# A change to a kernel

A Trainium2 kernel in raw Bass. Each change is traced through the code before it is run; then its result is given, and at the end why.

## The inputs

The reference program's inputs, by name, type and shape:

~~~text
L0_attn_x: float32 [16, 512, 128]
L0_attn_Wq: float32 [128, 128]
L0_attn_Wk: float32 [128, 128]
L0_attn_Wv: float32 [128, 128]
L0_attn_Wproj: float32 [128, 128]
L0_attn_lambda_q1: float32 [4]
L0_attn_lambda_k1: float32 [4]
L0_attn_lambda_q2: float32 [4]
L0_attn_lambda_k2: float32 [4]
L0_ffn_ln1_w: float32 [128]
L0_ffn_ln2_w: float32 [128]
L0_ffn_Wq: float32 [128, 128]
L0_ffn_Wk: float32 [128, 32]
L0_ffn_Wv: float32 [128, 32]
L0_ffn_Wo: float32 [128, 128]
L0_ffn_Wr: float32 [128, 8]
L0_ffn_Wg: float32 [8, 128, 256]
L0_ffn_Wu: float32 [8, 128, 256]
L0_ffn_Wd: float32 [8, 256, 128]
L1_attn_Wq: float32 [8, 128, 128]
L1_attn_bq: float32 [8, 128]
L1_attn_Wk: float32 [8, 128, 128]
L1_attn_bk: float32 [8, 128]
L1_attn_Wv: float32 [8, 128, 128]
L1_attn_bv: float32 [8, 128]
L1_attn_Wo: float32 [8, 128, 128]
L1_attn_bo: float32 [8, 128]
L1_attn_ln1_s: float32 [8, 128]
L1_attn_ln1_b: float32 [8, 128]
L1_attn_W1: float32 [8, 128, 512]
L1_attn_b1: float32 [8, 512]
L1_attn_W2: float32 [8, 512, 128]
L1_attn_b2: float32 [8, 128]
L1_attn_ln2_s: float32 [8, 128]
L1_attn_ln2_b: float32 [8, 128]
L1_ffn_fast_b: float32 [16, 16]
L1_ffn_w_fc: float32 [512, 128]
L1_ffn_w_proj: float32 [128, 512]
L1_ffn_u: float32 [512, 16]
L1_ffn_v: float32 [16, 128]
L1_ffn_gate: float32 []
~~~

## The kernel

This version passes the check below. Parts that the changes do not touch are left out, as marked.

~~~python
from contextlib import ExitStack
import concourse.bass as bass
from concourse import mybir
F32 = mybir.dt.float32
BF16 = mybir.dt.bfloat16
F32R = mybir.dt.float32r
ALU = mybir.AluOpType
ACT = mybir.ActivationFunctionType
AX = mybir.AxisListType
P = 128
SEQ = 512
NT = SEQ // P
# ... lines 13 to 34 left out
def grouped_attention(nc, C, XT, H, G, T, R, NB):
# ... lines 36 to 48 left out
    with ExitStack() as ctx:
        def sb(name, shape, dt=F32):
            return ctx.enter_context(nc.sbuf_tensor("ga_" + name, shape, dt))
        def sem(name):
            own.append(nc.alloc_semaphore(name="ga_" + name))
            return own[-1]
# ... lines 55 to 104 left out
        xn_ready = sem("xn_ready")
        h_ready = sem("h_ready")
        xT_filled = sem("xT_filled")
# ... lines 108 to 162 left out
        def exists(c):
            return 0 <= c < NB
# ... lines 165 to 170 left out
        def pe_program(pe):
# ... lines 172 to 175 left out
            def turn_x(c):
                bank_free()
                pe.wait_ge(xn_ready, c)
                for t in range(NT):
                    last = pe.transpose(M[:, t * P:(t + 1) * P], xn[:, t, :], C["ident"][:, :])
                last.then_inc(xT_filled, 1)
                taken[0] = (xT_copied, c)
# ... lines 183 to 209 left out
            def turn_max(c):
                bank_free()
                pe.wait_ge(shift_ready, c + 1)
                for t in range(NT):
                    last = pe.transpose(Mb[0:48, t * P:(t + 1) * P],
                                        mp[:, ROWS_AT[t], :, :, :].rearrange("p i j h -> p (i j h)"),
                                        C["identb"][:, :])
                last.then_inc(m_turned, 1)
                taken[0] = (mT_copied, c + 1)
# ... lines 219 to 333 left out
            def weigh(n, tiles):
                for j in tiles:
# ... lines 336 to 348 left out
            turn_x(1)
            scan(2)
            project_q(1)
            project_qs(1)
            project_kk(1)
            for b in range(-1, NB + 1):
                p, c, c2, c3, r = b - 1, b + 1, b + 2, b + 3, b - 2
                for s in range(8):
                    n = 8 * b + s + 1
                    m = 8 * b + s + 1 + AHEAD
                    group = 4 * b + s // 2 - 1
                    attending, scanning = 0 <= n < 8 * NB, 0 <= m < 8 * NB and b > -2
                    weighing = 0 <= group < 4 * NB
                    if attending:
                        score(n, 0)
                    if scanning:
                        max_scores(m, 0)
                    if attending:
                        score(n, 1)
                    if s == 0 and exists(p):
                        turn_o(p, 2)
                    if s == 1 and exists(r):
                        turn_h(r)
                    if s == 2 and exists(p):
                        turn_o(p, 3)
                    if s == 3 and exists(p):
# ... lines 375 to 382 stand in the diff
                        project_qs(c3)
                    if weighing and s % 2 == 0:
                        pe.wait_ge(probs, 6 * group + 6)
                        if group:
                            pe.wait_ge(o_copied, group)
                        weigh(group, FIRST[0])
                    if weighing and s % 2 == 1:
                        weigh(group, SECOND[0])
                    if scanning:
                        max_scores(m, 1)
                    if attending:
                        score(n, 2)
                    if scanning:
                        max_scores(m, 2)
                    if s == 0 and exists(c2):
                        sum_k(c2)
                    if s == 1 and exists(r):
                        route(r)
                    if s == 2 and exists(c2):
                        project_v(c2)
                    if s == 3 and exists(r):
# ... lines 404 to 411 stand in the diff
                        project_kk(c3)
                    if weighing and s % 2 == 0:
                        weigh(group, FIRST[1])
                    if weighing and s % 2 == 1:
                        weigh(group, SECOND[1]).then_inc(av_ready, 1)
        def act_program(act):
            def copy_xT(c):
                act.wait_ge(xT_filled, c)
                if c > 1:
                    act.wait_ge(v_filled, c - 1)
                act.activation(xnT[:, :], M[:, :], ACT.Copy).then_inc(xT_copied, 1)
            def copy_v(c):
                act.wait_ge(v_filled, c)
                if c >= BUF:
                    act.wait_ge(av_ready, 4 * (c - BUF + 1))
                else:
                    act.wait_ge(zeroed, 1)
                act.activation(V[c % BUF][:, :, :, 0:VD].rearrange("p t h d -> p (t h) d"),
                               M[:, 0:P].rearrange("p (a d) -> p a d", d=VD), ACT.Copy
                               ).then_inc(v_taken, 1)
            def copy_sum(c):
                act.wait_ge(k_summed, c)
                if c > 1:
                    act.wait_ge(k_split, c - 1)
                act.activation(restK[:, :], M[0:KV * HD, :], ACT.Copy).then_inc(sum_copied, 1)
            def copy_max(c):
                act.wait_ge(m_turned, c + 1)
                if c:
                    act.wait_ge(m_stored, 16 * c)
                act.activation(mT[:, :], Mb[0:48, 0:SEQ], ACT.Copy).then_inc(mT_copied, 1)
# ... lines 442 to 486 left out
            def ratios(r):
                act.wait_ge(gap_ready, r + 1)
                if r >= 2:
                    act.wait_ge(scattered[r % 2], 16 * 2 * NT * (r // 2))
                act.activation(ratio[:, r % 2, :], gap[:, r % 2, :], ACT.Exp).then_inc(ratio_ready, 1)
            act.preload_act_table_set("natural_log_exp_and_others")
            copy_xT(1)
            for b in range(-1, NB + 1):
                p, c, c2, c3, r = b - 1, b + 1, b + 2, b + 3, b - 2
                for s in range(8):
                    n = 8 * b + s + 1
                    attending = 0 <= n < 8 * NB
                    if s == 0 and exists(p):
                        copy_o(p, 2)
                    if s == 2 and exists(p):
                        copy_o(p, 3)
                    if s == 4 and exists(b):
                        copy_o(b, 0)
                    if s == 6 and exists(b):
                        copy_o(b, 1)
                    if attending:
                        exponentials(n, 0)
                    if s == 1 and exists(r):
# ... lines 510 to 517 stand in the diff
                    if s == 0 and exists(c2):
                        copy_sum(c2)
                    if s == 2 and exists(c2):
# ... lines 521 to 528 stand in the diff
            def scales(c):
                pool.wait_ge(stats_ready, c)
                pool.tensor_tensor(rstd[:, 0, :], mv[:, c % 2, :, 1], C["ln_eps"][:, :], ALU.add)
                pool.drain()
                pool.tensor_tensor(rstd[:, 0, :], rstd[:, 0, :], C["half"][:, 0:NT], ALU.pow)
                pool.drain()
                pool.tensor_tensor(rstd[:, 1, :], mv[:, c % 2, :, 1], rstd[:, 0, :], ALU.mult)
                pool.drain()
                pool.tensor_tensor(rstd[:, 1, :], rstd[:, 1, :], rstd[:, 0, :], ALU.mult)
                pool.drain()
                pool.tensor_tensor(rstd[:, 1, :], rstd[:, 1, :], C["ln_eps"][:, :], ALU.add)
                pool.drain()
                pool.tensor_tensor(rstd[:, 1, :], rstd[:, 1, :], C["half"][:, 0:NT], ALU.pow)
                pool.drain()
                pool.tensor_tensor(rstd[:, 2, :], rstd[:, 1, :], rstd[:, 0, :], ALU.mult
                                   ).then_inc(scales_ready, 1)
                pool.drain()
            def normalise(c):
                pool.wait_ge(xT_filled, c - 1)
                for t in range(NT):
                    last = pool.tensor_scalar(xn[:, t, :], tile_of(XT, c, t), mv[:, c % 2, t, 0:1],
                                              rstd[:, 2, t:t + 1], ALU.subtract, ALU.mult)
                last.then_inc(xn_ready, 1)
            def residual(c):
# ... lines 553 to 596 left out
            def scatter(r, j, tiles):
# ... lines 598 to 602 left out
                elif tiles[0] == 0:
# ... lines 604 to 609 left out
                for t in tiles:
# ... lines 611 to 624 left out
            for b in range(-1, NB + 1):
                p, c2, c3, r = b - 1, b + 2, b + 3, b - 2
                for s in range(8):
# ... lines 628 to 632 left out
                    if s == 3 and 2 <= c3 < NB:
                        scales(c3)
                        normalise(c3)
                    if s == 5 and 1 <= c3 < NB:
                        residual(c3)
# ... lines 638 to 647 left out
        def dve_program(v):
            def measure(c):
                if c > 2:
                    v.wait_ge(h_ready, c - 1)
                for t in range(NT):
                    v.bn_stats(stats[:, t, :], tile_of(XT, c, t))
                v.drain()
                for t in range(NT):
                    last = v.bn_aggr(mv[:, c % 2, t, :], stats[:, t, :])
                last.then_inc(stats_ready, 1)
            def centre(c):
                v.wait_ge(scales_ready, c)
                for t in range(NT):
                    last = v.tensor_scalar(xn[:, t, :], tile_of(XT, c, t), mv[:, c % 2, t, 0:1],
                                           rstd[:, 2, t:t + 1], ALU.subtract, ALU.mult)
                last.then_inc(xn_ready, 1)
# ... lines 664 to 830 left out
            measure(1)
            v.drain()
            measure(2)
# ... lines 834 to 837 left out
            centre(1)
# ... lines 839 to 847 left out
            for b in range(-1, NB + 1):
                p, c, c2, c3, r = b - 1, b + 1, b + 2, b + 3, b - 2
                for s in range(8):
# ... lines 851 to 862 left out
                    if s == 7 and exists(c3):
                        sines(c3)
# ... lines 865 to 872 left out
                    if s == 6 and exists(c3):
                        cosines(c3)
                    if s == 7 and exists(c3):
                        rotate_k(c3)
# ... lines 877 to 882 left out
                    if s == 5 and 3 <= b + 4 < NB:
                        measure(b + 4)
# ... lines 885 to 967 left out
def diff_attention(nc, C, XT, G, NB):
# ... lines 969 to 977 left out
    with ExitStack() as ctx:
        def sb(name, shape, dt=F32):
            return ctx.enter_context(nc.sbuf_tensor("da_" + name, shape, dt))
        def sem(name):
            own.append(nc.alloc_semaphore(name="da_" + name))
            return own[-1]
# ... lines 984 to 1000 left out
        qT = sb("qT", [P, 2, 8, SEQ], BF16)
        kT = sb("kT", [P, 2, 8, SEQ], BF16)
        V = sb("V", [P, 2, NT, 8, 32])
        PT = sb("PT", [P, RING, 2, HEAD_COLS])
        oT = sb("oT", [P, SEQ])
        heads_read = oT[:, 0:P]
        rsum = sb("rsum", [P, NT, 4])
        u = sb("u", [P, NT, 4, VD])
        y = sb("y", [P, NT, P])
        yT = sb("yT", [P, SEQ])
        masks = sb("masks", [P, 2, 2, P])
        stq = nc.dram_tensor("da_stq", (2, P, 6, SEQ), BF16, kind="Internal").ap()
        stk = nc.dram_tensor("da_stk", (2, P, 6, SEQ), BF16, kind="Internal").ap()
        SX = ctx.enter_context(nc.psum_tensor("da_SX", [P, 2, 512], F32))
        SY = ctx.enter_context(nc.psum_tensor("da_SY", [P, 3, 512], F32))
        O = ctx.enter_context(nc.psum_tensor("da_O", [P, 512], F32))
        M = ctx.enter_context(nc.psum_tensor("da_M", [P, 2, 512], F32))
        ident_loaded = sem("ident_loaded")
        w_loaded = sem("w_loaded")
        rope_loaded = sem("rope_loaded")
        heads_loaded = sem("heads_loaded")
        heads_ready = sem("heads_ready")
        lam_loaded = sem("lam_loaded")
# ... lines 1024 to 1030 stand in the diff
        zeroed = sem("zeroed")
        stats_ready = sem("stats_ready")
        rstd_ready = sem("rstd_ready")
        xn_ready = sem("xn_ready")
        xT_filled = sem("xT_filled")
        xT_copied = sem("xT_copied")
        filled = [sem("q_filled"), sem("k_filled")]
        turned_filled = [sem("qs_filled"), sem("ks_filled")]
        sq_ready = [sem("q_sq_ready"), sem("k_sq_ready")]
        sq_split = [sem("q_sq_split"), sem("k_sq_split")]
        cos_done = [sem("q_cos_done"), sem("k_cos_done")]
        sin_done = [sem("q_sin_done"), sem("k_sin_done")]
        rotated = [sem("q_rotated"), sem("k_rotated")]
        ss_filled = [sem("q_ss_filled"), sem("k_ss_filled")]
        ss_taken = [sem("q_ss_taken"), sem("k_ss_taken")]
        rs_ready = [sem("q_rs_ready"), sem("k_rs_ready")]
        normed = [sem("q_normed"), sem("k_normed")]
        one_ready = [sem("q_one_ready"), sem("k_one_ready")]
        two_ready = [sem("q_two_ready"), sem("k_two_ready")]
        split = [sem("q_split"), sem("k_split")]
        stored = [sem("q_stored"), sem("k_stored")]
        loaded = [[sem("q_loaded0"), sem("q_loaded1")], [sem("k_loaded0"), sem("k_loaded1")]]
        v_filled = sem("v_filled")
        v_taken = sem("v_taken")
# ... lines 1055 to 1075 left out
        g_rstd_ready = sem("g_rstd_ready")
# ... lines 1077 to 1089 left out
        def pe_program(pe):
            def turn_x(c):
                pe.wait_ge(xn_ready, c + 1)
                if c >= 2:
                    pe.wait_ge(o_used, 4 * (c - 2) + 1)
                elif c == 1:
                    pe.wait_ge(cos_done[Q], 1)
                    pe.wait_ge(sq_ready[Q], 1)
                else:
                    pe.wait_ge(ident_loaded, 16)
                for t in range(NT):
                    last = pe.transpose(M[:, 0, t * P:(t + 1) * P], xn[:, t, :], C["ident"][:, :])
                last.then_inc(xT_filled, 1)
# ... lines 1103 to 1287 left out
            turn_x(0)
# ... lines 1289 to 1295 left out
            turn_x(1)
# ... lines 1297 to 1302 left out
            for b in range(NB + 1):
                p, c, c2 = b - 1, b + 1, b + 2
                tail, now, then, next_but_one = b >= 1, b < NB, c < NB, c2 < NB
                for m in range(8):
# ... lines 1307 to 1334 left out
                    if m == 5 and c2 <= NB:
                        turn_x(c2)
                    if m == 6 and next_but_one:
# ... lines 1338 to 1342 left out
                    if m == 7 and next_but_one:
# ... lines 1344 to 1356 left out
        def act_program(act):
            def copy_xT(c):
                act.wait_ge(xT_filled, c + 1)
                if c:
                    act.wait_ge(v_filled, c)
                act.activation(xnT[:, :], M[:, 0, :], ACT.Copy).then_inc(xT_copied, 1)
# ... lines 1363 to 1409 left out
            copy_xT(0)
# ... lines 1411 to 1415 left out
            copy_xT(1)
# ... lines 1417 to 1422 left out
            for b in range(NB + 1):
                p, c, c2 = b - 1, b + 1, b + 2
                tail, then, next_but_one = b >= 1, c < NB, c2 < NB
                for m in range(8):
# ... lines 1427 to 1431 left out
                    if m == 6 and next_but_one:
                        square(c2, Q)
                    if m == 7 and next_but_one:
# ... lines 1435 to 1447 left out
                    if m == 5 and c2 <= NB:
                        copy_xT(c2)
        def pool_program(pool):
            def rsqrt_stats(c):
                pool.wait_ge(stats_ready, c + 1)
                pool.tensor_tensor(rstd[:, :], mv[:, :, 1], C["ln_eps"][:, :], ALU.add)
                pool.drain()
                pool.tensor_tensor(rstd[:, :], rstd[:, :], C["half"][:, 0:NT], ALU.pow
                                   ).then_inc(rstd_ready, 1)
# ... lines 1457 to 1477 left out
            def g_scales():
# ... lines 1479 to 1487 left out
                pool.drain()
                pool.tensor_tensor(both, both, C["ln_eps"][:, :], ALU.add)
                pool.drain()
                pool.tensor_tensor(both, both, C["half"][:, 0:NT], ALU.pow)
                pool.drain()
                pool.tensor_tensor(both, both, rstd0, ALU.mult).then_inc(g_rstd_ready, 1)
            def g_third_k():
                pool.wait_ge(two_ready[K], NB + 1)
                pool.tensor_tensor(parts[0:32, K, 2, :], restK, parts[0:32, K, 1, :], ALU.subtract
                                   ).then_inc(split[K], 1)
            pool.memset(G["ones"][:, :], 1.0).then_inc(g_ones_made, 1)
            rsqrt_stats(0)
            pool.wait_ge(heads_loaded, 16)
            pool.tensor_copy(heads[:, :], heads_read[:, :]).then_inc(heads_ready, 1)
            pool.memset(G["v0"][:, :, :, :], 0.0)
            pool.drain()
            pool.memset(G["v0"][:, :, :, 8:9], 1.0).then_inc(g_zeroed, 1)
            split_sq(0, Q)
            split_sq(0, K)
            rotate(0, Q)
            rotate(0, K)
            rsqrt_stats(1)
            third(0, Q)
# ... lines 1511 to 1518 stand in the diff
                        mask(n)
                    if m == 7 and c2 < NB:
                        split_sq(c2, Q)
                    if m == 0 and c < NB:
                        split_sq(c, K)
                        rotate(c, Q)
# ... lines 1525 to 1533 stand in the diff
                    if m == 3 and c < NB:
                        third(c, K)
                    if m == 4 and c == NB:
# ... lines 1537 to 1557 stand in the diff
                if c == 0 and x == Q:
                    v.wait_ge(rope_loaded, 16)
                v.tensor_tensor(rotA[:, x, :], lead(c, 0) if x == K else M[:, 0, :], rope[:, 0, :],
                                ALU.mult).then_inc(cos_done[x], 1)
            def sines(c, x):
                v.wait_ge(turned_filled[x], c + 1)
                if c:
                    v.wait_ge(split[x], c)
                v.tensor_tensor(rotB[:, x, :], lead(c, 1) if x == K else M[:, 1, :], rope[:, 1, :],
                                ALU.mult).then_inc(sin_done[x], 1)
            def split_one(c, x):
                v.wait_ge(rotated[x], c + 1)
                v.wait_ge(rs_ready[x], c + 1)
                v.tensor_tensor(rotA[:, x, :], rotA[:, x, :], rs[:, x, :], ALU.mult
                                ).then_inc(normed[x], 1)
                v.drain()
                if c:
                    v.wait_ge(stored[x], 48 * c)
                v.tensor_copy(parts[:, x, 0, :], rotA[:, x, :]).then_inc(one_ready[x], 1)
            def split_two(x):
                v.drain()
                v.tensor_tensor(rotB[:, x, :], rotA[:, x, :], parts[:, x, 0, :], ALU.subtract)
                v.drain()
                v.tensor_copy(parts[:, x, 1, :], rotB[:, x, :]).then_inc(two_ready[x], 1)
            def g_measure():
                v.wait_ge(out_done, 1)
                for t in range(NT):
                    v.bn_stats(stats[:, t, :], tile_of(XT, 0, t))
                v.drain()
# ... lines 1587 to 1599 stand in the diff
                                ).then_inc(cos_done[Q], 1)
            def g_rotate_k():
                v.wait_ge(g_kk_filled, 1)
                v.tensor_tensor(rotK, M[0:64, 0, :], G["k_rope"][:, :], ALU.mult).then_inc(g_kk_done, 1)
            def g_sines():
                v.wait_ge(turned_filled[Q], NB + 1)
                v.wait_ge(split[Q], NB)
                v.tensor_tensor(rotB[:, Q, :], M[:, 1, :], G["rope"][:, 1, :], ALU.mult
                                ).then_inc(sin_done[Q], 1)
            def g_split_q():
                v.wait_ge(rotated[Q], NB + 1)
                v.wait_ge(stored[Q], 48 * NB)
                v.tensor_copy(parts[:, Q, 0, :], rotA[:, Q, :])
                v.drain()
                v.tensor_tensor(rotB[:, Q, :], rotA[:, Q, :], parts[:, Q, 0, :], ALU.subtract)
                v.drain()
                v.tensor_copy(parts[:, Q, 1, :], rotB[:, Q, :]).then_inc(two_ready[Q], 1)
            def g_split_k():
                v.wait_ge(g_sum_copied, 1)
                v.wait_ge(stored[K], 48 * NB)
                v.tensor_copy(parts[0:32, K, 0, :], restK)
                v.drain()
                v.tensor_tensor(restK, restK, parts[0:32, K, 0, :], ALU.subtract)
                v.drain()
# ... lines 1624 to 1653 left out
                v.tensor_tensor(x, M[:, 1, :].rearrange("p (t d) -> p t d", t=NT), x, ALU.add
                                ).then_inc(out_done, 1)
            v.memset(C["half"][:, :], -0.5)
            v.memset(C["ln_eps"][:, :], LN_EPS)
            v.memset(C["rms_eps"][:, :], 2.0 ** -23)
            measure(0)
            centre(0)
            v.memset(V[:, :, :, :, :], 0.0)
            v.drain()
            v.memset(V[:, :, :, :, VD:VD + 1], 1.0).then_inc(zeroed, 1)
            cosines(0, Q)
            cosines(0, K)
            sines(0, Q)
            sines(0, K)
            measure(1)
            split_one(0, Q)
            split_two(Q)
            split_one(0, K)
            split_two(K)
            centre(1)
            v.wait_ge(lam_loaded, 16 * 4)
            v.tensor_tensor(lam[:, 0, :], lam[:, 0, :], lam[:, 1, :], ALU.mult)
            v.tensor_tensor(lam[:, 2, :], lam[:, 2, :], lam[:, 3, :], ALU.mult)
            v.drain()
# ... lines 1678 to 1683 stand in the diff
            v.tensor_tensor(lam_s[:, 5:6], lam_s[:, 3:4], lam_s[:, 4:5], ALU.add)
            v.drain()
            v.tensor_scalar(lam_s[:, 6:7], lam_s[:, 5:6], -C["lambda_init"], None, ALU.add)
            v.wait_ge(ident_loaded, 16)
            v.tensor_copy(C["identb"][:, :], C["ident"][:, :])
            v.wait_ge(masks_loaded, 16)
            v.tensor_copy(C["half_masks"][:, :, :, :], masks[:, :, :, :])
            v.wait_ge(g_loaded, 16 * 7)
            wq, wk, wv, lnw = (G[n] for n in ("wq", "wk", "wv", "lnw"))
# ... lines 1693 to 1700 stand in the diff
                    sines(c, K)
                if c == NB:
# ... lines 1703 to 1711 stand in the diff
                if then:
                    split_one(c, Q)
                    split_two(Q)
                if c == NB:
                    g_split_q()
                if tail:
                    combine(p, 3)
                if then:
                    split_one(c, K)
                if c == NB:
                    g_split_k()
                if now:
# ... lines 1724 to 1745 stand in the diff
                    g_rotate_k()
                if now:
                    copy_o(b, 2)
# ... lines 1749 to 1755 stand in the diff
                sp.wait_ge(one_ready[Q], c + 1)
                sp.wait_ge(two_ready[Q], c + 1)
                sp.wait_ge(split[Q], c + 1)
                sp.dma_start(stq[c % 2, :, 0:3, :], parts[:, Q, 0:3, :]).then_inc(stored[Q], 16)
                sp.dma_start(stq[c % 2, :, 3:5, :], parts[:, Q, 0:2, :]).then_inc(stored[Q], 16)
                sp.dma_start(stq[c % 2, :, 5:6, :], parts[:, Q, 0:1, :]).then_inc(stored[Q], 16)
            def store_k(c):
                if c >= 2:
                    sp.wait_ge(loaded[K][1], 32 * (c - 1))
                sp.wait_ge(one_ready[K], c + 1)
                sp.dma_start(stk[c % 2, :, 0:3, :], parts[:, K, 0:1, :].to_broadcast([P, 3, SEQ])
                             ).then_inc(stored[K], 16)
                sp.wait_ge(two_ready[K], c + 1)
                sp.dma_start(stk[c % 2, :, 3:5, :], parts[:, K, 1:2, :].to_broadcast([P, 2, SEQ])
                             ).then_inc(stored[K], 16)
                sp.wait_ge(split[K], c + 1)
                sp.dma_start(stk[c % 2, :, 5:6, :], parts[:, K, 2:3, :]).then_inc(stored[K], 16)
            def load(c, x, dram, T, half):
                if half == 0:
                    sp.wait_ge(stored[x], 48 * (c + 1))
                    if c >= 2:
                        sp.wait_ge(y_scored, 8 * (c - 1))
                for e in range(2):
                    sp.dma_start(
                        T[64 * e:64 * e + KR, c % 2, 4 * half:4 * half + 4, :],
                        dram[c % 2].rearrange("(p e d) s n -> e (d s) p n", e=2, d=HD)[e][
                            :, 4 * half:4 * half + 4, :]
                    ).then_inc(loaded[x][half], 16)
            load_x(0)
            sp.dma_start(C["ident"][:, :], C["ident_dram"]).then_inc(ident_loaded, 16)
            sp.dma_start(w[:, :, :], C["a_w_dram"]).then_inc(w_loaded, 16)
            sp.dma_start(rope[:, :, :], C["a_rope_dram"]).then_inc(rope_loaded, 16)
            sp.dma_start(heads_read[:, :], C["heads_dram"]).then_inc(heads_loaded, 16)
            load_x(1)
            for i in range(4):
# ... lines 1791 to 1796 stand in the diff
            sp.dma_start(G["wk"][:, :], C["g_wk_dram"]).then_inc(g_loaded, 16)
            sp.dma_start(G["wv"][:, :], C["g_wv_dram"]).then_inc(g_loaded, 16)
            sp.dma_start(G["lnw"][:, :], C["ln1w_dram"]).then_inc(g_loaded, 16)
            sp.dma_start(G["rope"][:, :, :], C["g_rope_dram"]).then_inc(g_loaded, 16)
            sp.dma_start(G["k_rope"][:, :], C["k_rope_dram"]).then_inc(g_loaded, 16)
            sp.dma_start(G["pair_sum"][:, :], C["pair_sum_dram"]).then_inc(g_loaded, 16)
            sp.wait_ge(g_ones_made, 1)
            for e in range(2):
                sp.dma_start(G["k0"][64 * e + KR:64 * e + KR + 3, :, :],
                             G["ones"][:, :].unsqueeze(1).to_broadcast([3, 4, SEQ])
                             ).then_inc(g_ones_loaded, 16)
            for c in range(NB):
                store_q(c)
                store_k(c)
                load(c, Q, stq, qT, 0)
# ... lines 1812 to 1819 stand in the diff
                         ).then_inc(g_stored[Q], 16)
            sp.dma_start(G["stq"][0, :, 3:5, :], parts[:, Q, 1:2, :].to_broadcast([P, 2, SEQ])
                         ).then_inc(g_stored[Q], 16)
            sp.dma_start(G["stq"][0, :, 5:6, :], parts[:, Q, 2:3, :]).then_inc(g_stored[Q], 16)
            sp.wait_ge(split[K], NB + 1)
            sp.dma_start(G["stk"][0, :, 0:3, :], parts[0:32, K, 0:3, :]).then_inc(g_stored[K], 16)
            sp.dma_start(G["stk"][0, :, 3:5, :], parts[0:32, K, 0:2, :]).then_inc(g_stored[K], 16)
            sp.dma_start(G["stk"][0, :, 5:6, :], parts[0:32, K, 0:1, :]).then_inc(g_stored[K], 16)
            sp.wait_ge(g_stored[Q], 48)
            for e in range(2):
                sp.dma_start(G["q0"][64 * e:64 * e + KR, :, :],
                             G["stq"][0].rearrange("(p e d) s n -> e (d s) p n", e=2, d=HD)[e]
                             ).then_inc(g_landed, 16)
            sp.wait_ge(g_stored[K], 48)
            for e in range(2):
                sp.dma_start(G["k0"][64 * e:64 * e + KR, :, :],
                             G["stk"][0].rearrange("(g d) s n -> (d s) g n", d=HD)).then_inc(g_landed, 16)
            sp.wait_ge(g_ones_loaded, 32)
            sp.wait_ge(g_landed, 64)
        with nc.Block() as block:
            block.sync(sp_program)
            block.tensor(pe_program)
            block.scalar(act_program)
            block.gpsimd(pool_program)
# ... lines 1844 to 1856 left out
def expert_tiles(nc, C, H, K, R, W, NBLK, NB):
    F = 256
    FC = F // P
    XR = 4
# ... lines 1861 to 1868 left out
    with ExitStack() as ctx:
# ... lines 1870 to 1873 left out
        def sem(name):
            own.append(nc.alloc_semaphore(name="moe_" + name))
            return own[-1]
# ... lines 1877 to 1894 left out
        x_loaded = [sem("x_loaded%d" % k) for k in range(XR)]
# ... lines 1896 to 1943 left out
        def pe_program(pe):
            def turn(j):
                pe.wait_ge(x_loaded[j % XR], 16 * (j // XR + 1))
# ... lines 1947 to 2115 left out
        def dve_program(v):
# ... lines 2117 to 2129 left out
            def address(j):
                v.wait_ge(x_loaded[j % XR], 16 * (j // XR + 1))
# ... lines 2132 to 2251 left out
            def plan_rest(k):
                vecs, used, over, plan = (K[n] for n in ("vecs", "used", "over", "plan"))
                n, tiles, below = (K["count"][:, i, :] for i in range(3))
# ... lines 2255 to 2262 left out
                if k == 1:
                    v.drain()
                    v.tensor_reduce(tiles, over[:, 0:16, :].rearrange("p k e -> p e k"), AX.X, ALU.add)
                    v.drain()
                    v.tensor_tensor(n, tiles, used[:, 0:E], ALU.subtract)
                if k == 2:
                    v.drain()
                    v.tensor_tensor(tiles, used[:, 1:E + 1], tiles, ALU.subtract)
# ... lines 2271 to 2278 left out
                if k == 4:
# ... lines 2280 to 2282 left out
                    v.tensor_tensor(over[:, 0:REST, :], over[:, 0:REST, :],
                                    tiles.unsqueeze(1).to_broadcast([P, REST, E]), ALU.mult)
# ... lines 2285 to 2380 left out
        def sp_program(sp):
            def load_x(j):
                row = sp.value_load(R["plan"][0:1, 0, j:j + 1], min_val=0, max_val=LAST_ROW)
                sp.dma_start(x[:, j % XR, :, :], rows_of(R["xs"], row)).then_inc(x_loaded[j % XR], 16)
# ... lines 2385 to 2399 left out
            for j in range(XR):
                load_x(j)
# ... lines 2402 to 2413 left out
            for j in range(TILES):
# ... lines 2415 to 2419 left out
                if j + XR < TILES:
                    sp.wait_ge(x_turned, j + 1)
                    sp.wait_ge(dest_ready, j + 1)
                    load_x(j + XR)
# ... lines 2424 to 2441 left out
def collect(nc, C, XT, H, XC, R, L, NB):
# ... lines 2443 to 2445 left out
    with ExitStack() as ctx:
        def sb(name, shape, dt=F32):
            return ctx.enter_context(nc.sbuf_tensor("tc_" + name, shape, dt))
        def sem(name):
            own.append(nc.alloc_semaphore(name="tc_" + name))
            return own[-1]
# ... lines 2452 to 2465 left out
        rstd_ready = sem("rstd_ready")
        xn_ready = sem("xn_ready")
        x_turned = sem("x_turned")
        x_copied = sem("x_copied")
        def pe_program(pe):
# ... lines 2471 to 2479 left out
            def turn_x(b):
                pe.wait_ge(xn_ready, b + 1)
                if b >= 2:
                    pe.wait_ge(x_copied, b - 1)
                for t in range(NT):
                    last = pe.transpose(M[:, b % 2, t * P:(t + 1) * P], xn[:, b % 2, t, :],
                                        C["ident"][:, :])
                last.then_inc(x_turned, 1)
            for b in range(AR):
                add_experts(b)
            for b in range(NB):
                if b + AR < NB:
                    add_experts(b + AR)
                turn_x(b)
        def act_program(act):
            def normalise(b):
                u, i = (b // 2) % 2, b % 2
                act.wait_ge(rstd_ready, b // 2 + 1)
# ... lines 2498 to 2502 left out
                last.then_inc(xn_ready, 1)
# ... lines 2504 to 2511 left out
        def pool_program(pool):
# ... lines 2513 to 2516 left out
            def scales(u):
                pool.wait_ge(stats_ready, 2 * u + 2)
                if u >= 2:
                    pool.wait_ge(xn_ready, 2 * u - 2)
# ... lines 2521 to 2529 left out
                pool.tensor_scalar(o, o, -1.0, None, ALU.mult).then_inc(rstd_ready, 1)
# ... lines 2531 to 2543 left out
        def dve_program(v):
# ... lines 2545 to 2552 left out
            def measure(b):
                if b:
                    v.wait_ge(stats_ready, b)
                for t in range(NT):
                    v.bn_stats(stats[:, t, :], XT[:, NT * b + t, :])
                v.drain()
                if b >= 4:
                    v.wait_ge(rstd_ready, b // 2 - 1)
                for t in range(NT):
                    last = v.bn_aggr(mv[:, (b // 2) % 2, b % 2, t, :], stats[:, t, :])
                last.then_inc(stats_ready, 1)
            v.memset(L["eps"][:, :], 1e-6)
            for b in range(NB):
                add_experts(b)
                measure(b)
# ... lines 2568 to 2605 left out
def ternary_stage(nc, C, XT, XC, W, NB):
# ... lines 2607 to 2610 left out
    with ExitStack() as ctx:
# ... lines 2612 to 2615 left out
        def sem(name):
            return C["sems"].enter_context(nc.semaphore("ff_" + name))
# ... lines 2618 to 2633 left out
        rstd_ready = sem("rstd_ready")
        xn_ready = sem("xn_ready")
        xT_filled = sem("xT_filled")
# ... lines 2637 to 2645 left out
        def pe_program(pe):
# ... lines 2647 to 2653 left out
            def turn(c):
                pe.wait_ge(xn_ready, c - 1)
# ... lines 2656 to 2660 left out
                last.then_inc(xT_filled, 1)
# ... lines 2662 to 2697 left out
        def act_program(act):
            def copy_xT(c):
                act.wait_ge(xT_filled, c - 1)
                act.wait_ge(h_filled, KC * (c - 1))
                act.activation(xT[:, c % 2, 0, :], M[:, :], ACT.Copy).then_inc(xT_high_ready, 1)
            for b in range(NB):
# ... lines 2704 to 2710 left out
                if 2 <= b + 1 < NB:
                    copy_xT(b + 1)
        def pool_program(pool):
            def rsqrt_stats(c):
                pool.wait_ge(stats_ready, c - 1)
                pool.tensor_tensor(rstd[:, c % 2, :], mv[:, c % 2, :, 1], C["ln_eps"][:, :],
                                   ALU.add)
                pool.drain()
                pool.tensor_tensor(rstd[:, c % 2, :], rstd[:, c % 2, :], C["half"][:, 0:NT],
                                   ALU.pow).then_inc(rstd_ready, 1)
            for b in range(NB):
# ... lines 2722 to 2727 left out
                if b + 2 < NB:
                    rsqrt_stats(b + 2)
        def dve_program(v):
# ... lines 2731 to 2736 left out
            def measure(c):
                for t in range(NT):
                    v.bn_stats(stats[:, c % 2, t, :], XT[:, 4 * c + t, :])
                v.drain()
                for t in range(NT):
                    last = v.bn_aggr(mv[:, c % 2, t, :], stats[:, c % 2, t, :])
                last.then_inc(stats_ready, 1)
            def centre(c):
                v.wait_ge(rstd_ready, c - 1)
                if c >= 4:
                    v.wait_ge(xT_filled, c - 3)
                for t in range(NT):
                    last = v.tensor_scalar(xn[:, c % 2, t, :], XT[:, 4 * c + t, :],
                                           mv[:, c % 2, t, 0:1], rstd[:, c % 2, t:t + 1],
                                           ALU.subtract, ALU.mult)
                last.then_inc(xn_ready, 1)
# ... lines 2753 to 2763 left out
            for b in range(NB):
# ... lines 2765 to 2772 left out
                if b + 2 < NB:
                    add_back(b + 2)
                    measure(b + 2)
                if b:
                    give(b - 1)
                if b + 2 < NB:
                    centre(b + 2)
# ... lines 2780 to 2804 left out
def load_block(sp, C, R, L, k, before=None):
# ... lines 2806 to 2813 left out
def linear_blocks(nc, C, R, XT, XC, xT, L, NBLK, NB):
# ... lines 2815 to 2817 left out
    with ExitStack() as ctx:
# ... lines 2819 to 2822 left out
        def sem(name):
            return C["sems"].enter_context(nc.semaphore("lb_" + name))
# ... lines 2825 to 3145 left out
        def pool_program(pool):
            def rsqrt_stats(i, ready, mv, out, done):
                pool.wait_ge(ready, i + 1)
                pool.tensor_tensor(out[:, :], mv[:, :, 1], eps[:, 0:1].to_broadcast([P, NT]), ALU.add)
                pool.drain()
                pool.tensor_tensor(out[:, :], out[:, :], C["half"][:, 0:NT], ALU.pow
                                   ).then_inc(done, 1)
# ... lines 3153 to 3170 left out
            def part(g, old, on):
# ... lines 3172 to 3183 left out
                if on(1):
                    rsqrt_stats(g - 1, stats1_ready, mv1, rstd1, rstd1_ready)
# ... lines 3186 to 3191 left out
                if on(4):
                    rsqrt_stats(g - 4, stats2_ready, mv2, rstd2, rstd2_ready)
# ... lines 3194 to 3205 left out
        def dve_program(v):
            def measure(M, stats, mv, ready):
                for t in range(NT):
                    v.bn_stats(stats[:, t, :], M[:, t * P:(t + 1) * P])
                v.drain()
                for t in range(NT):
                    last = v.bn_aggr(mv[:, t, :], stats[:, t, :])
                last.then_inc(ready, 1)
            def centre(M, mv, rstd, z, ready):
                for t in range(NT):
                    last = v.tensor_scalar(z[:, t, :], M[:, t * P:(t + 1) * P], mv[:, t, 0:1],
                                           rstd[:, t:t + 1], ALU.subtract, ALU.mult)
                last.then_inc(ready, 1)
            def part(g, old, on):
                if on(2):
# ... lines 3221 to 3224 left out
                    centre(M1, mv1, rstd1, z1, z1_ready)
# ... lines 3226 to 3241 left out
                if on(5):
# ... lines 3243 to 3246 left out
                    centre(M2, mv2, rstd2, z2, z2_ready)
# ... lines 3248 to 3261 left out
                if on(1):
                    v.wait_ge(y1_turned, g - 1 + 1)
                    measure(M1, stats1, mv1, stats1_ready)
# ... lines 3265 to 3270 left out
                if on(4):
                    v.wait_ge(y2_turned, g - 4 + 1)
                    measure(M2, stats2, mv2, stats2_ready)
# ... lines 3274 to 3320 left out
    NB, NBLK = C["x_dram"].shape[0], C["bqkv_dram"].shape[0]
# ... lines 3322 to 3451 left out
~~~

## The check

Each version is built for the chip and then run in the instruction-level simulator with its race detector on. The run must end, and the outputs must be finite and agree with the reference within bounds. A version can fail by a data race, a semaphore race, a deadlock, NaN or inf, wrong values, a read of memory that it has not written, or a refusal by the build. The simulator fills memory that was never written with NaN and refuses most reads of bytes that still belong to an earlier tile.

## Change 1, to the kernel above

~~~diff
--- before.py
+++ after.py
@@ -375,8 +375,8 @@
                         turn_y(p)
                     if s == 4 and exists(b):
                         turn_o(b, 0)
-                    if s == 5 and exists(c3):
-                        turn_x(c3)
+                    if s == 5 and exists(c):
+                        turn_max(c)
                     if s == 6 and exists(b):
                         turn_o(b, 1)
                     if s == 7 and exists(c3):
@@ -404,8 +404,8 @@
                         rank(r)
                     if s == 4 and exists(p):
                         project_out(p)
-                    if s == 5 and exists(c):
-                        turn_max(c)
+                    if s == 5 and exists(c3):
+                        turn_x(c3)
                     if s == 6 and exists(c3):
                         project_q(c3)
                     if s == 7 and exists(c3):
@@ -510,8 +510,8 @@
                         copy_h(r)
                     if s == 3 and exists(p):
                         copy_yT(p)
-                    if s == 5 and exists(c3):
-                        copy_xT(c3)
+                    if s == 5 and exists(c):
+                        copy_max(c)
                     if attending:
                         exponentials(n, 1)
                         exponentials(n, 2)
@@ -521,8 +521,8 @@
                         copy_v(c2)
                     if s == 3 and exists(r):
                         ratios(r)
-                    if s == 5 and exists(c):
-                        copy_max(c)
+                    if s == 5 and exists(c3):
+                        copy_xT(c3)
                     if s == 6 and 0 <= p < NB - 1:
                         squares(p)
         def pool_program(pool):
@@ -1024,7 +1024,7 @@
         wout_loaded = sem("wout_loaded")
         masks_loaded = sem("masks_loaded")
         iota_loaded = sem("iota_loaded")
-        x_loaded = [sem("x_loaded0"), sem("x_loaded1")]
+        x_loaded = [sem("x_loaded0"), sem("x_loaded1"), sem("x_loaded2")]
         lam_sums = sem("lam_sums")
         lam_exps = sem("lam_exps")
         lam_ready = sem("lam_ready")
@@ -1511,8 +1511,9 @@
             third(0, K)
             mask(0)
             split_sq(1, Q)
+            rsqrt_stats(2)
             for b in range(NB):
-                c, c2 = b + 1, b + 2
+                c, c2, c3 = b + 1, b + 2, b + 3
                 for m in range(8):
                     n = 8 * b + m + 1
                     if n < 8 * NB:
@@ -1525,9 +1526,9 @@
                         rotate(c, K)
                     if m == 0 and c == NB:
                         rotate(c, Q)
-                    if m == 1 and c2 < NB:
-                        rsqrt_stats(c2)
-                    if m == 1 and c2 == NB:
+                    if m == 1 and c3 < NB:
+                        rsqrt_stats(c3)
+                    if m == 1 and c3 == NB:
                         g_scales()
                     if m == 2 and c <= NB:
                         third(c, Q)
@@ -1537,21 +1538,23 @@
                         g_third_k()
         def dve_program(v):
             def measure(c):
-                v.wait_ge(x_loaded[c % 2], 16 * (c // 2 + 1))
+                v.wait_ge(x_loaded[c % 3], 16 * (c // 3 + 1))
                 for t in range(NT):
                     v.bn_stats(stats[:, t, :], tile_of(XT, c, t))
                 v.drain()
                 for t in range(NT):
                     last = v.bn_aggr(mv[:, t, :], stats[:, t, :])
                 last.then_inc(stats_ready, 1)
-            def centre(c):
-                v.wait_ge(rstd_ready, c + 1)
-                if c:
-                    v.wait_ge(xT_filled, c)
-                for t in range(NT):
+            def centre(c, tiles=range(NT)):
+                if tiles[0] == 0:
+                    v.wait_ge(rstd_ready, c + 1)
+                    if c:
+                        v.wait_ge(xT_filled, c)
+                for t in tiles:
                     last = v.tensor_scalar(xn[:, t, :], tile_of(XT, c, t), mv[:, t, 0:1],
                                            rstd[:, t:t + 1], ALU.subtract, ALU.mult)
-                last.then_inc(xn_ready, 1)
+                if tiles[-1] == NT - 1:
+                    last.then_inc(xn_ready, 1)
             def cosines(c, x):
                 v.wait_ge(filled[x], c + 1)
                 v.wait_ge(sq_ready[x], c + 1)
@@ -1587,13 +1590,15 @@
                 for t in range(NT):
                     last = v.bn_aggr(G["mv0"][:, t, :], stats[:, t, :])
                 last.then_inc(g_stats_ready, 1)
-            def g_centre():
-                v.wait_ge(g_rstd_ready, 1)
-                v.wait_ge(xT_filled, NB)
-                for t in range(NT):
+            def g_centre(tiles):
+                if tiles[0] == 0:
+                    v.wait_ge(g_rstd_ready, 1)
+                    v.wait_ge(xT_filled, NB)
+                for t in tiles:
                     last = v.tensor_scalar(xn[:, t, :], tile_of(XT, 0, t), G["mv0"][:, t, 0:1],
                                            G["rstd0"][:, 1, t:t + 1], ALU.subtract, ALU.mult)
-                last.then_inc(xn_ready, 1)
+                if tiles[-1] == NT - 1:
+                    last.then_inc(xn_ready, 1)
             def g_cosines():
                 v.wait_ge(filled[Q], NB + 1)
                 v.tensor_tensor(rotA[:, Q, :], M[:, 0, :], G["rope"][:, 0, :], ALU.mult
@@ -1678,6 +1683,7 @@
             v.tensor_reduce(lam_s[:, 0:2], lam[:, 0:4:2, :], AX.X, ALU.add).then_inc(lam_sums, 1)
             cosines(1, Q)
             cosines(1, K)
+            measure(2)
             v.wait_ge(lam_exps, 1)
             v.tensor_scalar(lam_s[:, 4:5], lam_s[:, 2:3], -1.0, None, ALU.mult)
             v.drain()
@@ -1693,8 +1699,9 @@
             v.tensor_scalar(wq[:, :, :], wq[:, :, :], lnw[:, 0:1], None, ALU.mult)
             v.tensor_scalar(wk[:, :], wk[:, :], lnw[:, 0:1], None, ALU.mult)
             v.tensor_scalar(wv[:, :], wv[:, :], lnw[:, 0:1], None, ALU.mult).then_inc(g_scaled, 1)
+            centre(2)
             for b in range(NB + 1):
-                p, c, c2 = b - 1, b + 1, b + 2
+                p, c, c2, c3 = b - 1, b + 1, b + 2, b + 3
                 tail, now, then, next_but_one = b >= 1, b < NB, c < NB, c2 < NB
                 if then:
                     sines(c, Q)
@@ -1703,9 +1710,9 @@
                     g_sines()
                 if tail:
                     combine(p, 2)
-                if next_but_one:
-                    measure(c2)
-                if c2 == NB:
+                if c3 < NB:
+                    measure(c3)
+                if c3 == NB:
                     g_measure()
                 if tail:
                     copy_o(p, 3)
@@ -1724,22 +1731,26 @@
                     copy_o(b, 0)
                 if then:
                     split_two(K)
-                if next_but_one:
-                    centre(c2)
-                if c2 == NB:
-                    g_centre()
                 if now:
                     combine(b, 0)
                 if tail:
                     add_out(p)
                 if now:
                     copy_o(b, 1)
+                if c3 < NB:
+                    centre(c3, (0, 1))
+                if c3 == NB:
+                    g_centre((0, 1))
                 if next_but_one:
                     cosines(c2, Q)
                 if c2 == NB:
                     g_cosines()
                 if now:
                     combine(b, 1)
+                if c3 < NB:
+                    centre(c3, (2, 3))
+                if c3 == NB:
+                    g_centre((2, 3))
                 if next_but_one:
                     cosines(c2, K)
                 if c2 == NB:
@@ -1749,7 +1760,7 @@
         def sp_program(sp):
             def load_x(b):
                 sp.dma_start(XT[:, 4 * b:4 * b + 4, :], C["x_dram"][b].rearrange("(t p) d -> p t d", p=P)
-                             ).then_inc(x_loaded[b % 2], 16)
+                             ).then_inc(x_loaded[b % 3], 16)
             def store_q(c):
                 if c >= 2:
                     sp.wait_ge(loaded[Q][1], 32 * (c - 1))
@@ -1791,6 +1802,7 @@
                 sp.dma_start(lam[:, i, :], C["lam_dram"][i].unsqueeze(0).to_broadcast([P, 4])
                              ).then_inc(lam_loaded, 16)
             sp.dma_start(wout[:, :], C["a_wout_dram"]).then_inc(wout_loaded, 16)
+            load_x(2)
             sp.dma_start(masks[:, :, :, :], C["masks_dram"]).then_inc(masks_loaded, 16)
             sp.dma_start(C["iota8"][:, :], C["iota8_dram"]).then_inc(iota_loaded, 16)
             sp.dma_start(G["wq"][:, :, :], C["g_wq_dram"]).then_inc(g_loaded, 16)
@@ -1812,8 +1824,8 @@
                 load(c, K, stk, kT, 0)
                 load(c, Q, stq, qT, 1)
                 load(c, K, stk, kT, 1)
-                if c + 2 < NB:
-                    load_x(c + 2)
+                if c + 3 < NB:
+                    load_x(c + 3)
             sp.wait_ge(iota_loaded, 16)
             sp.wait_ge(split[Q], NB + 1)
             sp.dma_start(G["stq"][0, :, 0:3, :], parts[:, Q, 0:1, :].to_broadcast([P, 3, SEQ])
~~~

### Trace

1. Hunks in order.
   - PE s==5, first place: `turn_x(c3)` becomes `turn_max(c)`. PE s==5, second place: the reverse. These touch M/Mb, `taken[0]`, `m_turned` and `xT_filled`.
   - ACT s==5: `copy_max(c)` moves ahead of `exponentials(n, 1)`, and `copy_xT(c3)` goes after. These touch mT and xnT.
   - `x_loaded` in `diff_attention` grows to three semaphores; `measure` and `load_x` index modulo 3.
   - Pool: `rsqrt_stats(2)` moves before the loop; in the loop it runs for c3, and `g_scales()` runs at c3 == NB.
   - DVE: `centre` and `g_centre` take tile halves. `measure(2)` and `centre(2)` move before the loop. In the loop, c3 replaces c2 for measure and centre, and the halves are issued later.
   - SP: `load_x(2)` is issued early, then `load_x(c + 3)`.

2. Bank handover in the swap. Each turn calls `bank_free()`, then sets `taken[0]` to the copy that empties the bank.
   - PE now records `(mT_copied, c + 1)`, then `(xT_copied, c3)`. ACT performs copy_max and then copy_xT, in the same order.
   - At s==6 `turn_o(b, 1)` calls for a free bank after xT_copied c3. ACT issues that copy at the end of s==5, before `copy_o(b, 1)`.
   - The `taken[0]` lines are set in program order, so the swap carries the right token. `bank_free` itself is left out.

3. Does the earlier turn_max wait for scores that PE has not issued? It waits `shift_ready >= c + 1`, which should need every item of block c, 8b+8 to 8b+15.
   - In the first place at s==5, all items up to m = 8b+5+AHEAD are complete, plus part 0 of the next.
   - This is enough if AHEAD is 10 or more. With AHEAD = 9, parts 1 and 2 of item 8b+15 would follow the wait, and PE would hang.
   - AHEAD is left out. The loop starts with m = AHEAD-7 at b=-1, s=0, and the last scan before the loop is `scan(2)`. Read as an item index, as in the neighbouring `project_q(1)`, the loop starts at item 3 and AHEAD is 10, so block c ends at s==4. Read as a count, AHEAD is 9.
   - The index reading fits the neighbours better. The lines that raise shift_ready on DVE are also out of view, so this remains the main open risk.

4. ACT in the swap. `copy_max(c)` waits m_turned c+1 and m_stored 16c. PE issues turn_max before `score(n, 2)` but after `score(n, 1)`; the exponentials held behind copy_max are not needed by turn_max through any printed line. `copy_xT(c3)` waits xT_filled c3 and v_filled c3-1 = c2, and `project_v(c2)` was issued at s==2. project_q(c3) comes at s==6. Nothing crosses.

5. Semaphores modulo 3. Block c adds 16 to x_loaded[c % 3], and measure waits 16*(c//3+1). Block 3 reuses semaphore 0.
   - SP issues load_x(3) after `load(0, ...)`, which waits `stored[x] >= 48`.
   - Those stores need q and k of block 0, and hence measure(0), which already waited for load 0.
   - The same chain covers 4 after 1 and 5 after 2. No wait can be met by mixed increments.

6. Can measure(c3) starve? At b it needs load_x(b+3), issued after load(b). Earlier, measure(b+2) needed load_x(b+2), issued after the same load(b). Stores of block b rest on split_one, split_two and third of iteration b-1. load_x(2) stands among SP loads with no printed wait before it. measure(2) reads XT rows 8 to 11, which that load writes.

7. mv and rstd are single buffers.
   - measure(2) writes mv after centre(1) on the same DVE queue; centre(1) had waited rstd_ready 2, so Pool's read of mv was complete.
   - rsqrt_stats(2) writes rstd after stats_ready 3, signalled by measure(2), which is behind centre(1).
   - The middle trip b=2: measure(5) follows centre(4)'s tiles 2 and 3 from b=1, and rsqrt_stats(5) at m==1 waits stats_ready 6. The last centre is NB-1 at b=NB-4.
   - VectorE is a strict FIFO in the Trainium skill's PSUM page; the reuse of `mv` does not rest on that alone. Here these are write-after-read cases: the `v.drain()` in `measure` stands between centre's reads of mv and the `bn_aggr` writes, and Pool's write of rstd waits stats_ready, while the fresh mv and rstd values reach centre through rstd_ready.

8. xn reuse. The first half of centre(c3) waits xT_filled c3, meaning turn_x(c2), at PE m==5 of the same b. Does this close a loop?
   - The next DVE instruction, `cosines(c2, Q)`, waits filled[Q] c2+1, which itself needs turn_x(c2). So the new wait asks for nothing later than its neighbour already asked.
   - turn_x(c2) needs xn_ready c2+1, given by centre(c2) one iteration earlier, and o_used 4b+1 from `combine(b, 0)`, which precedes on DVE.
   - For b=0: centre(2) before the loop waits xT_filled 2 from turn_x(1), also before the loop. It holds.
   - The second half increments xn_ready once; tiles 0 and 1 precede it in DVE order, with the wait taken in the first half.

9. Before the loop, Pool waits stats_ready 3 after `split_sq(1, Q)`. DVE's measure(2) follows `cosines(1, K)`, which waits filled[K] 2 and sq_ready[K] 2. The sq_split[K] value for block 0 was given earlier by split_sq(0, K); split_sq(1, K) is later in Pool, but cosines does not name it. centre(2) then waits rstd_ready 3, behind mask(0). mask(0) rests on block-0 q, k and probabilities, whose DVE work is earlier. The bodies on PE and ACT are left out, but no cycle shows.

10. `g_measure` waits `out_done >= 1`, first raised by add_out(0) at b=1. It now runs at the head of b = NB-3, so NB-3 must be at least 2.
    - With NB = 4 it would run at b=1, ahead of add_out(0) on the same queue, and hang.
    - `if u >= 2` in collect's scales and `if c >= 4` in ternary_stage's centre have an effect only for larger NB. The printed code points to 6 or more, for example 8, where g_measure is at b=5. That leaves the order sound.

11. g_centre at b=NB-3 waits xT_filled NB, which turn_x(NB-1) at m==5 of that b gives. turn_x(NB) at b=NB-2 needs xn_ready NB+1, and centre(0..NB-1) plus g_centre give NB+1. g_scales at Pool m==1, b=NB-3, follows g_measure. Block 0 of XT is final after add_out(0), so early statistics are right.

12. Weighing. The diff_attention pipeline closes throughout. The remaining dangers are both hangs: shift_ready against an unseen AHEAD, and NB against out_done. Both readings of the visible code favour a run that ends. The riskiest new access is the xn write in `centre(c3, (0, 1))`, closed by `v.wait_ge(xT_filled, c)`. The forecast is a pass, with a deadlock as the main alternative.

Verdict before the run: it passes the check (chance of passing: 71 in 100).

### Result

The version passed the check. It also gave the right result on a Trainium2 chip.

## Why change 1 passed

A near version failed with a semaphore race:

~~~text
SemaphoreRace: SP (I-63) increments semaphore 109:da_x_loaded0 from 16 to 32 and is not ordered after DVE (I-7481)'s wait for it >= 16, which can be met by SP (I-52) (incremented it to 16) and also by this update: on hardware the wait may pass after either.
~~~

From that version to this one:

~~~diff
--- before.py
+++ after.py
@@ -1025,5 +1025,5 @@
         masks_loaded = sem("masks_loaded")
         iota_loaded = sem("iota_loaded")
-        x_loaded = [sem("x_loaded0"), sem("x_loaded1")]
+        x_loaded = [sem("x_loaded0"), sem("x_loaded1"), sem("x_loaded2")]
         lam_sums = sem("lam_sums")
         lam_exps = sem("lam_exps")
@@ -1539,5 +1539,5 @@
         def dve_program(v):
             def measure(c):
-                v.wait_ge(x_loaded[c % 2], 16 * (c // 2 + 1))
+                v.wait_ge(x_loaded[c % 3], 16 * (c // 3 + 1))
                 for t in range(NT):
                     v.bn_stats(stats[:, t, :], tile_of(XT, c, t))
@@ -1761,5 +1761,5 @@
             def load_x(b):
                 sp.dma_start(XT[:, 4 * b:4 * b + 4, :], C["x_dram"][b].rearrange("(t p) d -> p t d", p=P)
-                             ).then_inc(x_loaded[b % 2], 16)
+                             ).then_inc(x_loaded[b % 3], 16)
             def store_q(c):
                 if c >= 2:
~~~

The change adds `load_x(2)` to SP's opening run of loads. No wait stands among the printed SP lines from `load_x(0)` to it, so both transfers can be in flight while DVE has not yet taken `measure(0)`'s wait for 16. What keeps this right is `x_loaded[b % 3]` with `v.wait_ge(x_loaded[c % 3], 16 * (c // 3 + 1))`: blocks 0, 1 and 2 each have their own semaphore. Block 3 reuses the first only after `load(0, ...)` has waited `stored[x]` for 48. Those stores wait on `one_ready`, raised by DVE's `split_one(0, ...)`, which stands behind `measure(0)` in DVE's program.

The near version kept `% 2`. Its message has SP I-63 raise `da_x_loaded0` from 16 to 32, unordered after DVE I-7481's wait for 16, which I-52 should meet. These are likely `load_x(2)`, `measure(0)` and `load_x(0)`; the printed code puts `load_x(2)` eleven DMAs after `load_x(0)`, as 52 and 63 do.

The rule comes from the message. The Trainium skill's DMA page gives the chip side: two DMAs in flight on one semaphore can fill the count before the first has fully landed. The kernel before the change was protected because `load_x(c + 2)` followed `load(c, ...)`. The changed version was also right on the chip; the near version has no chip run shown.

The trace in hindsight. The forecast was right. Step 5 decided it: the reuse order 3 after 0, 4 after 1, 5 after 2, closed by `stored[x] >= 48` and its chain back to `measure(0)`. Step 6 noted that `load_x(2)` has no printed wait before it, yet the last step named the `xn` write as the riskiest access. Step 3 guessed AHEAD, step 10 guessed NB, and steps 2, 8 and 9 leaned on left-out bodies such as `bank_free`, `combine` and `mask`. The pass settles that neither the early `turn_max(c)` nor the early `g_measure` hangs at the tested sizes; it does not print AHEAD or NB.

To carry over. When a prefetch is issued one block earlier and a wait takes one load's count, check that the new DMA does not share a completion semaphore with an earlier load when it is ordered after neither that load's wait nor the increments which that wait counts; one cure is to rotate as many semaphores as such loads can be in flight.
